# A change to a kernel

A Trainium2 kernel in Tile. Each change is traced through the code before it is run; then its result is given, and at the end why.

## The reference

~~~python
import numpy as np
import jax
import jax.numpy as jnp
def _softmax(x, axis=-1):
    return jax.nn.softmax(x, axis=axis)
def _gelu(x):
    return jax.nn.gelu(x, approximate=True)
def _silu(x):
    return jax.nn.silu(x)
def _sigmoid(x):
    return jax.nn.sigmoid(x)
def _layernorm(x, axis=-1, eps=1e-05):
    m = jnp.mean(x, axis=axis, keepdims=True)
    v = jnp.var(x, axis=axis, keepdims=True)
    return (x - m) / jnp.sqrt(v + eps)
def _scatter_add(tgt, idx, src, axis=0):
    return tgt.at[idx].add(src)
def _segment_sum(src, seg, n):
    return jax.ops.segment_sum(src, seg, n)
kernel_name = 'mk_adaln_d1_jaxref_r8_563a82'
def setup_inputs(seed: int=0):
    np.random.seed(seed)
    _w = jnp.asarray
    def _L0_attn_setup():
        import jax, jax.numpy as jnp
        import numpy as np
        D_HEAD = 64
        MASK_FILL = -1000000.0
        key = jax.random.key(seed)
        ks = jax.random.split(key, 5)
        batch, seq, d_model, n_heads, d_head = (4, 256, 128, 16, D_HEAD)
        bound_qkv = float(np.sqrt(6.0 / (d_model + n_heads * d_head)))
        bound_out = float(np.sqrt(6.0 / (d_head + n_heads * d_model)))
        return {'resid': jax.random.normal(ks[0], (batch, seq, d_model), dtype=jnp.float32), 'W_Q': jax.random.uniform(ks[1], (d_model, n_heads, d_head), jnp.float32, -bound_qkv, bound_qkv), 'W_K': jax.random.uniform(ks[2], (d_model, n_heads, d_head), jnp.float32, -bound_qkv, bound_qkv), 'W_V': jax.random.uniform(ks[3], (d_model, n_heads, d_head), jnp.float32, -bound_qkv, bound_qkv), 'W_out': jax.random.uniform(ks[4], (d_head, n_heads, d_model), jnp.float32, -bound_out, bound_out), 'b_out': jnp.zeros((d_model,), dtype=jnp.float32)}
    _L0_attn_in = _L0_attn_setup()
    def _L0_ffn_setup():
        import jax, jax.numpy as jnp
        import numpy as np
        from jax import lax
        D = 128
        H = 512
        E = 8
        TOPK = 2
        key = jax.random.key(seed)
        ks = jax.random.split(key, 7)
        s = 0.02
        return {'x': jax.random.normal(ks[0], (2, 256, D), dtype=jnp.float32), 'W1': jax.random.normal(ks[1], (E, D, H), dtype=jnp.float32) * s, 'b1': jnp.zeros((E, H), dtype=jnp.float32), 'W2': jax.random.normal(ks[2], (E, H, D), dtype=jnp.float32) * s, 'b2': jnp.zeros((E, D), dtype=jnp.float32), 'Wr': jax.random.normal(ks[3], (D, E), dtype=jnp.float32) * s, 'br': jnp.zeros((E,), dtype=jnp.float32)}
    _L0_ffn_in = _L0_ffn_setup()
    _L0_c = _w((lambda *s: np.random.randn(*s).astype(np.float32) * 0.05)(16, 128))
    _L0_wmod = _w((lambda *s: np.random.randn(*s).astype(np.float32) * 0.05)(128, 6 * 128) * 128 ** (-0.5))
    _d = {'L0_attn_resid': _L0_attn_in['resid'], 'L0_attn_W_Q': _L0_attn_in['W_Q'], 'L0_attn_W_K': _L0_attn_in['W_K'], 'L0_attn_W_V': _L0_attn_in['W_V'], 'L0_attn_W_out': _L0_attn_in['W_out'], 'L0_attn_b_out': _L0_attn_in['b_out'], 'L0_ffn_W1': _L0_ffn_in['W1'], 'L0_ffn_b1': _L0_ffn_in['b1'], 'L0_ffn_W2': _L0_ffn_in['W2'], 'L0_ffn_b2': _L0_ffn_in['b2'], 'L0_ffn_Wr': _L0_ffn_in['Wr'], 'L0_ffn_br': _L0_ffn_in['br'], 'L0_c': _L0_c, 'L0_wmod': _L0_wmod}
    _x0 = _d['L0_attn_resid']
    _d['L0_attn_resid'] = jax.random.normal(jax.random.fold_in(jax.random.key(seed), 1), (16, 512, 128), dtype=_x0.dtype)
    del _x0
    return _d
def reference(L0_attn_resid, L0_attn_W_Q, L0_attn_W_K, L0_attn_W_V, L0_attn_W_out, L0_attn_b_out, L0_ffn_W1, L0_ffn_b1, L0_ffn_W2, L0_ffn_b2, L0_ffn_Wr, L0_ffn_br, L0_c, L0_wmod):
    def _L0_attn_ref(resid, W_Q, W_K, W_V, W_out, b_out):
        import jax, jax.numpy as jnp
        import numpy as np
        D_HEAD = 64
        MASK_FILL = -1000000.0
        seq = resid.shape[1]
        d_head = W_Q.shape[-1]
        q = jnp.einsum('bsd,dhk->bshk', resid, W_Q)
        k = jnp.einsum('bsd,dhk->bshk', resid, W_K)
        v = jnp.einsum('bsd,dhk->bshk', resid, W_V)
        scores = jnp.einsum('bqhk,bkhd->bhqd', q, k.astype(q.dtype)) if False else jnp.einsum('bqhc,bshc->bhqs', q, k)
        scores = scores / jnp.sqrt(jnp.asarray(d_head, dtype=scores.dtype))
        causal_mask = jnp.triu(jnp.ones((seq, seq), dtype=bool), k=1)
        scores = jnp.where(causal_mask, MASK_FILL, scores)
        probs = jax.nn.softmax(scores, axis=-1)
        z = jnp.einsum('bhqs,bshc->bqhc', probs, v)
        out = jnp.einsum('bqhc,chd->bqd', z, W_out) + b_out
        return out
    def _L0_ffn_ref(x, W1, b1, W2, b2, Wr, br):
        import jax, jax.numpy as jnp
        import numpy as np
        from jax import lax
        D = 128
        H = 512
        E = 8
        TOPK = 2
        B, S, _ = x.shape
        xf = x.reshape(-1, D)
        logits = xf @ Wr + br
        topv, _ = lax.top_k(logits, TOPK)
        thresh = topv[:, TOPK - 1:TOPK]
        masked = jnp.where(logits >= thresh, logits, -jnp.inf)
        weights = jax.nn.softmax(masked, axis=-1)
        h = jax.nn.gelu(jnp.einsum('td,edh->eth', xf, W1) + b1[:, None, :], approximate=False)
        expert_out = jnp.einsum('eth,ehd->etd', h, W2) + b2[:, None, :]
        out = jnp.einsum('etd,te->td', expert_out, weights)
        return out.reshape(B, S, D)
    x = L0_attn_resid
    mod = (_silu(L0_c) @ L0_wmod).reshape(L0_c.shape[0], 6, 1, -1)
    sa, ca, ga, sb, cb, gb = (mod[:, 0], mod[:, 1], mod[:, 2], mod[:, 3], mod[:, 4], mod[:, 5])
    ga = (2 * (ga >= 0) - 1) * jnp.maximum(jnp.abs(ga), 0.25)
    gb = (2 * (gb >= 0) - 1) * jnp.maximum(jnp.abs(gb), 0.25)
    h = _layernorm(x, axis=-1) * (1 + ca) + sa
    x = x + ga * _L0_attn_ref(h, L0_attn_W_Q, L0_attn_W_K, L0_attn_W_V, L0_attn_W_out, L0_attn_b_out)
    h = _layernorm(x, axis=-1) * (1 + cb) + sb
    x = x + gb * _L0_ffn_ref(h, L0_ffn_W1, L0_ffn_b1, L0_ffn_W2, L0_ffn_b2, L0_ffn_Wr, L0_ffn_br)
    return x
_drawn_inputs = setup_inputs
def setup_inputs(seed=0):
    import zlib
    import numpy as np
    out = dict(_drawn_inputs(seed))
    spreads = {'L0_attn_b_out': (0.0, 0.338),
     'L0_ffn_b1': (0.0, 0.8),
     'L0_ffn_b2': (0.0, 0.487),
     'L0_ffn_br': (0.0, 0.46)}
    factors = {'L0_attn_W_Q': 8.0,
     'L0_attn_W_K': 8.0,
     'L0_attn_W_V': 4.134,
     'L0_attn_W_out': 4.081,
     'L0_ffn_W1': 5.97,
     'L0_ffn_W2': 5.39,
     'L0_ffn_Wr': 3.655}
    for name, (base, spread) in spreads.items():
        noise = np.random.default_rng([zlib.crc32(name.encode()), seed]).standard_normal(out[name].shape)
        drawn = base * np.exp(spread * noise) if base else spread * noise
        out[name] = jnp.asarray(drawn.astype(out[name].dtype))
    for name, factor in factors.items():
        out[name] = (out[name] * factor).astype(out[name].dtype)
    return out
~~~

## The kernel

This version passes the check below. Parts that the changes do not touch are left out, as marked.

~~~python
from contextlib import ExitStack
import concourse.bass as bass
import concourse.tile as tile
from concourse import mybir
from concourse._compat import with_exitstack
from concourse.bass import ts
from concourse.masks import make_causal_mask, make_identity
FP = mybir.dt.float32
I32 = mybir.dt.int32
AF = mybir.ActivationFunctionType
ALU = mybir.AluOpType
AX = mybir.AxisListType
P = 128
EPS = 1e-5
MASKED = -1e30
@with_exitstack
def kernel_body(
    ctx: ExitStack,
    tc: tile.TileContext,
    resid: bass.AP,
    w_q: bass.AP,
    w_k: bass.AP,
# ... lines 23 to 34 left out
):
    nc = tc.nc
    B, S, D = resid.shape
    NH, DH = w_q.shape[1:]
    E, _, HID = w1.shape
    assert D == P and 2 * DH == P and S == 512 and NH == 16 and E == 8
    NT = S // P
    NP = NH // 2
    VH = 2 if NH * DH > 512 else 1
    VW = NH * DH // VH
    NHC = HID // P
    DENSE = B - 1
    GROUPS = [list(range(0, B // 2)), list(range(B // 2, DENSE))]
    GROUP_OF = {b: g for g, members in enumerate(GROUPS) for b in members}
    TT = 256
    C = TT // P
    GT = [len(members) * NT for members in GROUPS]
    NST = [2 * n * P // TT + E - 1 for n in GT]
    ROWW = HID + NHC * D + D + NHC
    QSCALE = 1.0 / float(DH) ** 0.5
    const = ctx.enter_context(tc.tile_pool(name="const", bufs=1))
    work = ctx.enter_context(tc.tile_pool(name="work", bufs=2))
    small = ctx.enter_context(tc.tile_pool(name="small", bufs=3))
    ring = ctx.enter_context(tc.tile_pool(name="ring", bufs=4, space=bass.MemoryType.PSUM))
    def banks(name):
        return ring.tile([P, 2, 512], FP, tag="ring", name=name)
    def bank(name):
        return banks(name)[:, 0, :]
    rt = ctx.enter_context(tc.tile_pool(name="rt", bufs=1))
    dram = ctx.enter_context(tc.tile_pool(name="dram", bufs=1, space=bass.MemoryType.DRAM))
    ET = mybir.EngineType
    in_order = tc.manual_schedule(engines={ET.PE, ET.DVE, ET.Activation, ET.SP})
    in_order.__enter__()
    class Pinned:
        last, free = None, []
        def behind(self, ins, others):
            for other in others:
                tc.add_manual_dep(
                    ins,
                    other.name,
                    mybir.DependencyInfo(mybir.DependencyClass.NoSync, mybir.DependencyReason.DATA),
                    reason="program order",
                )
        def call(self, name, free, *args, **kw):
            made = getattr(nc.gpsimd, name)(*args, **kw)
            self.behind(made.ins, [self.last] if self.last else [])
            if free:
                self.free.append(made.ins)
            else:
                self.behind(made.ins, self.free)
                self.last, self.free = made.ins, []
            return made
        def __getattr__(self, name):
            return lambda *args, **kw: self.call(name, False, *args, **kw)
    gpsimd = Pinned()
    c_sb = const.tile([B, D], FP, name="c_sb")
    nc.sync.dma_start(out=c_sb, in_=c)
    x_tiles = {}
    def load_x(b):
        x = work.tile([P, NT, D], FP, tag="x", name=f"x_{b}", bufs=3)
        nc.sync.dma_start(out=x, in_=resid[b].rearrange("(t p) d -> p t d", p=P))
        x_tiles[b] = x
    load_x(0)
    wmod_sb = work.tile([P, 6, D], FP, tag="pT", name="wmod_sb")
    nc.scalar.dma_start(out=wmod_sb, in_=wmod.rearrange("k (j d) -> k j d", d=D))
    wq_sb = const.tile([P, NH * DH], FP, name="wq_sb")
    nc.scalar.dma_start(out=wq_sb, in_=w_q.rearrange("d h k -> d (h k)"))
    wk_sb = const.tile([P, NH * DH], FP, name="wk_sb")
    nc.sync.dma_start(out=wk_sb, in_=w_k.rearrange("d h k -> d (h k)"))
    wv_sb = const.tile([P, NH * DH], FP, name="wv_sb")
    nc.scalar.dma_start(out=wv_sb, in_=w_v.rearrange("d h k -> d (h k)"))
    load_x(1)
    wo_sb = const.tile([P, NP, D], FP, name="wo_sb")
# ... lines 108 to 110 left out
    bo_sb = const.tile([P, D], FP, name="bo_sb")
    nc.gpsimd.dma_start(out=bo_sb, in_=b_out.partition_broadcast(P))
    br_sb = const.tile([P, E], FP, name="br_sb")
    nc.gpsimd.dma_start(out=br_sb, in_=b_r.partition_broadcast(P))
    wr_sb = const.tile([P, E], FP, name="wr_sb")
    nc.gpsimd.dma_start(out=wr_sb, in_=w_r)
    b1_sb = const.tile([E * NHC, P], FP, name="b1_sb")
    nc.gpsimd.dma_start(out=b1_sb, in_=b1.rearrange("e (k p) -> (e k) p", p=P))
    ident = const.tile([P, P], FP, name="ident")
    make_identity(nc, ident)
    mask = const.tile([P, S], FP, name="mask")
    nc.gpsimd.memset(mask, 0.0)
    make_causal_mask(nc, mask[:, S - P : S], MASKED)
    half = const.tile([P, NT], FP, name="half")
    nc.gpsimd.memset(half, -0.5)
    sg = const.tile([B, D], FP, name="sg")
# ... lines 127 to 132 left out
    scT = const.tile([P, B], FP, name="scT")
# ... lines 134 to 137 left out
    modT = const.tile([P, 2, B], FP, name="modT")
# ... lines 139 to 143 left out
    graw = const.tile([B, 2 * D], FP, name="graw")
    nc.vector.tensor_copy(graw, ps[:B, : 2 * D])
    gneg = work.tile([B, 2 * D], FP, tag="o", name="gneg")
    nc.vector.tensor_scalar_mul(gneg, graw, -1.0)
    gate = const.tile([B, 2 * D], FP, name="gate")
# ... lines 149 to 155 left out
    shift_scale = const.tile([B, 2 * D], FP, name="shift_scale")
    nc.vector.tensor_copy(shift_scale, ps[:B, : 2 * D])
    nc.vector.tensor_scalar_add(shift_scale[:, D:], shift_scale[:, D:], 1.0)
    def gate_rows(b, k, name):
        ps = bank(f"ps_{name}_{b}")
        nc.tensor.matmul(ps[:, :D], ident[:B, b : b + 1].to_broadcast([B, P]), gate[:, k * D : (k + 1) * D], start=True, stop=True)
        g = small.tile([P, D], FP, tag="gate", name=f"{name}_{b}", bufs=2)
        nc.vector.tensor_copy(g, ps[:, :D])
        return g
    ps = bank("ps_b1")
    nc.tensor.transpose(ps[:, : E * NHC], b1_sb, ident[: E * NHC, : E * NHC])
    b1T = const.tile([P, E * NHC], FP, name="b1T")
    nc.vector.tensor_copy(b1T, ps[:, : E * NHC])
    wall = dram.tile([E * P, ROWW], FP, name="wall")
    zero = const.tile([P, 2 * D], FP, name="zero")
    nc.gpsimd.memset(zero, 0.0)
    hs = [dram.tile([NST[g] * TT, D], FP, name=f"hs_{g}") for g in range(len(GROUPS))]
    ys = [dram.tile([NST[g] * TT, D], FP, name=f"ys_{g}") for g in range(len(GROUPS))]
    def lay_out():
        nc.sync.dma_start(out=wall[:, :HID], in_=w1.rearrange("e d h -> (e d) h"))
        for k in range(NHC):
            nc.sync.dma_start(
                out=wall[:, HID + k * D : HID + (k + 1) * D].rearrange("(e p) d -> e p d", p=P),
                in_=w2[:, k * P : (k + 1) * P, :],
            )
        nc.sync.dma_start(
            out=wall[:, HID + NHC * D : HID + NHC * D + D].rearrange("(e p) d -> e p d", p=P),
            in_=b2.unsqueeze(1).to_broadcast([E, P, D]),
        )
        nc.sync.dma_start(
            out=wall[:, ROWW - NHC :].rearrange("(e p) k -> p e k", p=P),
            in_=b1T.rearrange("p (e k) -> p e k", k=NHC),
        )
        for g in range(len(GROUPS)):
            nc.sync.dma_start(
                out=hs[g].rearrange("(s p c) d -> p s (c d)", p=P, c=C),
                in_=zero.unsqueeze(1).to_broadcast([P, NST[g], 2 * D]),
            )
    after = const.tile([P, P], FP, name="after")
# ... lines 195 to 199 left out
    ones = const.tile([P, P], FP, name="ones")
    nc.gpsimd.memset(ones, 1.0)
    full_tiles = [n * P // TT for n in GT]
    tile_rows = const.tile([P, max(full_tiles)], FP, name="tile_rows")
    nc.gpsimd.iota(tile_rows, pattern=[[TT, max(full_tiles)]], base=0, channel_multiplier=0,
                   allow_small_or_imprecise_dtypes=True)
    slot_no = const.tile([P, max(NST)], FP, name="slot_no")
    nc.gpsimd.iota(slot_no, pattern=[[1, max(NST)]], base=0, channel_multiplier=0,
                   allow_small_or_imprecise_dtypes=True)
    part_no = const.tile([P, 1], FP, name="part_no")
# ... lines 210 to 213 left out
    def layernorm(b, which):
        x = x_tiles[b]
        n = f"{b}_{which}"
        st = small.tile([P, NT, nc.vector.BN_STATS_DIM], FP, tag="st", name=f"st_{n}", bufs=2)
        mv = small.tile([P, NT, nc.vector.BN_AGGR_DIM], FP, tag="mv", name=f"mv_{n}", bufs=2)
        for t in range(NT):
            nc.vector.bn_stats(out=st[:, t, :], in_=x[:, t, :])
            nc.vector.bn_aggr(out=mv[:, t, :], in_=st[:, t, :])
        rstd = small.tile([P, NT], FP, tag="rstd", name=f"rstd_{n}", bufs=2)
        nc.vector.tensor_scalar_add(rstd, mv[:, :, 1], EPS)
        gpsimd.tensor_tensor(rstd, rstd, half, ALU.pow)
        xn = work.tile([P, NT, D], FP, tag="xn", name=f"xn_{n}")
        xn_tiles[b, which] = (xn, mv, rstd)
    def normalise(b, which):
        xn, mv, rstd = xn_tiles[b, which]
        for t in range(NT):
            nc.vector.tensor_scalar(
                xn[:, t, :], x_tiles[b][:, t, :], mv[:, t, 0:1], rstd[:, t : t + 1], ALU.subtract, ALU.mult
            )
    def transposed(b, hT):
        xn, _, _ = xn_tiles.pop((b, 0))
        ps = bank(f"ps_hT_{b}")
        for t in range(NT):
            nc.tensor.transpose(ps[:, ts(t, P)], xn[:, t, :], ident)
        nc.scalar.activation(
            hT, ps, AF.Identity, bias=modT[:, 0, b : b + 1], scale=modT[:, 1, b : b + 1]
        )
    row_tiles = {}
    def modulation_rows(b):
        ps = bank(f"ps_row_{b}")
        nc.tensor.matmul(ps[:, : 2 * D], ident[:B, b : b + 1].to_broadcast([B, P]), shift_scale, start=True, stop=True)
        row = small.tile([P, 2 * D], FP, tag="row", name=f"row_{b}", bufs=2)
        row_tiles[b] = row
        evictions.append(lambda: nc.scalar.copy(row, ps[:, : 2 * D]))
    h2 = {}
    h2_rows = {b: dram.tile([S, D], FP, name=f"h2_rows_{b}") for b in range(B)}
    x_rows = {b: dram.tile([S, D], FP, name=f"x_rows_{b}") for b in range(DENSE)}
    def in_rows(a):
        return a.rearrange("(t p) d -> p t d", p=P)
    def second_norm(b):
        x = x_tiles[b]
        _, mv, rstd = xn_tiles[b, 1]
        xn, _, _ = xn_tiles.pop((b, 1))
        row = row_tiles.pop(b)
        off = small.tile([P, NT], FP, tag="off", name=f"off_{b}", bufs=2)
        nc.vector.scalar_tensor_tensor(off, mv[:, :, 0], -1.0, rstd, ALU.mult, ALU.mult)
        for t in range(NT):
            gpsimd.tensor_scalar(
                xn[:, t, :], x[:, t, :], rstd[:, t : t + 1], off[:, t : t + 1], ALU.mult, ALU.add
            )
        full = [P, NT, D]
        gpsimd.tensor_tensor(xn, xn, row[:, D:].unsqueeze(1).to_broadcast(full), ALU.mult)
        gpsimd.tensor_tensor(xn, xn, row[:, :D].unsqueeze(1).to_broadcast(full), ALU.add)
        h2[b] = xn
        if b != DENSE:
            nc.sync.dma_start(out=in_rows(x_rows[b]), in_=x)
        nc.sync.dma_start(out=in_rows(h2_rows[b]), in_=xn)
# ... lines 271 to 276 left out
    def project_qk(b, n):
        ps = banks(f"ps_qk_{b}_{n}")
        nc.tensor.matmul(ps[:, 0, :], wq_sb[:, ts(n, P)], hT1[b], start=True, stop=True)
        nc.tensor.matmul(ps[:, 1, :], wk_sb[:, ts(n, P)], hT1[b], start=True, stop=True)
        qk = work.tile([P, 2, S], FP, tag="qk", name=f"qk_{b}_{n}")
        qk_tiles[b, n] = qk
        evictions.append(lambda: nc.scalar.copy(qk, ps))
    def project_v(b, vh, half_of):
        if half_of == 0:
            v_tiles[b, vh] = work.tile([P, NT, VW], FP, tag="v", name=f"v_{b}_{vh}")
        v = v_tiles[b, vh]
        ps = banks(f"ps_v_{b}_{vh}_{half_of}")
        for k in range(2):
            t = 2 * half_of + k
            nc.tensor.matmul(ps[:, k, :], hT1[b][:, ts(t, P)], wv_sb[:, ts(vh, VW)], start=True, stop=True)
        evictions.append(lambda: nc.scalar.copy(v[:, 2 * half_of : 2 * half_of + 2, :], ps))
    def evict():
        while evictions:
            evictions.pop(0)()
    def scores(b, n, tiles):
        qk = qk_tiles[b, n]
        ps = banks(f"sc_{b}_{n}_{tiles[0]}")
        at = {}
# ... lines 300 to 309 left out
        p = work.tile([P, 2, off], FP, tag=f"p_{tiles[0]}", name=f"p_{b}_{n}_{tiles[0]}")
        den = small.tile([P, len(tiles), 2], FP, tag=f"den_{tiles[0]}", name=f"den_{b}_{n}_{tiles[0]}")
# ... lines 312 to 314 left out
    def masked_max(b, n, tiles, got):
        ps, p, _, at = got
        nmax = small.tile([P, len(tiles), 2], FP, tag=f"nmax_{tiles[0]}", name=f"nmax_{b}_{n}_{tiles[0]}")
# ... lines 318 to 331 left out
        return nmax
    def exps(tiles, got, nmax):
        _, p, den, at = got
        for k, i in enumerate(tiles):
            for j in range(2):
                r = slice(at[i], at[i] + (i + 1) * P)
                nc.scalar.activation(
                    p[:, j, r], p[:, j, r], AF.Exp, bias=nmax[:, k, j : j + 1], scale=-1.0,
                    accum_out=den[:, k, j : j + 1],
                )
    def divide(b, n, tiles, got):
        _, p, den, at = got
        rden = small.tile([P, len(tiles), 2], FP, tag=f"rden_{tiles[0]}", name=f"rden_{b}_{n}_{tiles[0]}")
        nc.vector.reciprocal(rden, den)
        for k, i in enumerate(tiles):
            for j in range(2):
                r = slice(at[i], at[i] + (i + 1) * P)
                gpsimd.tensor_scalar(p[:, j, r], p[:, j, r], rden[:, k, j : j + 1], 1.0, ALU.mult, ALU.mult)
    def transposes(b, n, tiles):
        if tiles[0] == 0:
            pT_tiles[b, n] = work.tile([P, 2, NT, S], FP, tag="pT", name=f"pT_{b}_{n}")
        pT = pT_tiles[b, n]
# ... lines 354 to 365 left out
        def copy():
            for i, off in copies:
                nc.vector.tensor_copy(
                    pT[:, :, : i + 1, ts(i, P)],
                    ps[:, :, off : off + (i + 1) * P].rearrange("p j (t q) -> p j t q", q=P),
                )
        return copy
    def z(b, n):
        v, pT = v_tiles[b, n // (NP // VH)], pT_tiles.pop((b, n))
# ... lines 375 to 385 left out
        zT = work.tile([P, S], FP, tag="zT", name=f"zT_{b}_{n}", bufs=NP + 2)
        nc.scalar.copy(zT, ps)
        zT_tiles[b, n] = zT
    def attend(cur, prev, nxt, first=(), middle=(), last=()):
        if cur:
            a = scores(*cur, (0, 1))
            c = scores(*cur, (2,))
            a_max = masked_max(*cur, (0, 1), a)
            exps((0, 1), a, a_max)
            c_max = masked_max(*cur, (2,), c)
            exps((2,), c, c_max)
        for task in first:
            task()
        if prev:
            copy = transposes(*prev, (3,))
        if nxt:
            project_qk(*nxt)
        if prev:
            copy()
        if cur:
            divide(*cur, (0, 1), a)
            divide(*cur, (2,), c)
        evict()
        if cur:
            d = scores(*cur, (3,))
            d_max = masked_max(*cur, (3,), d)
            exps((3,), d, d_max)
        if prev:
            z(*prev)
        for task in middle:
            task()
        if cur:
            copy = transposes(*cur, (0, 1))
            divide(*cur, (3,), d)
            copy()
            transposes(*cur, (2,))()
        for task in last:
            task()
    hT2 = {}
    attn_out = {}
    def project_out(b, half_of):
        if half_of == 0:
            attn_out[b] = bank(f"ps_o_{b}")
        ps = attn_out[b]
        for t in range(2 * half_of, 2 * half_of + 2):
            for n in range(NP):
                nc.tensor.matmul(
                    ps[:, ts(t, D)],
                    zT_tiles[b, n][:, ts(t, P)],
                    wo_sb[:, n, :],
                    start=(n == 0),
                    stop=(n == NP - 1),
                )
    def attended(b):
        x = x_tiles[b]
        ga = gate_rows(b, 0, "ga")
        o = work.tile([P, NT, D], FP, tag="o", name=f"o_{b}")
        ps3 = attn_out.pop(b).rearrange("p (t d) -> p t d", d=D)
        nc.vector.tensor_tensor(o, ps3, bo_sb.unsqueeze(1).to_broadcast([P, NT, D]), ALU.add)
        gpsimd.tensor_tensor(o, o, ga.unsqueeze(1).to_broadcast([P, NT, D]), ALU.mult)
        gpsimd.tensor_tensor(x, x, o, ALU.add)
    logit_banks = {}
    def logits(b):
        ps = bank(f"ps_r_{b}")
        for t in range(NT):
            nc.tensor.matmul(ps[:, ts(t, E)], hT2[b][:, ts(t, P)], wr_sb, start=True, stop=True)
        logit_banks[b] = ps
    most = const.tile([P, 1], FP, name="most")
    nc.vector.memset(most, 0.0)
    class Group:
        def __init__(self, g, tiles):
            self.wt = rt.tile([P, tiles, E], FP, tag="wt", name=f"wt_{g}")
            self.sel = rt.tile([P, tiles, E], FP, tag="sel", name=f"sel_{g}")
            self.more = rt.tile([P, tiles, E], FP, tag=f"more_{g}", name=f"more_{g}")
    groups = {}
    dense_wt = const.tile([P, NT, E], FP, name="dense_wt")
    def weights(b):
        ps = logit_banks.pop(b)
        lg = small.tile([P, NT, E], FP, tag="lg", name=f"lg_{b}", bufs=2)
        top = small.tile([P, NT, 8], FP, tag="top", name=f"top_{b}", bufs=2)
        den = small.tile([P, NT], FP, tag="rd", name=f"rd_{b}", bufs=2)
# ... lines 467 to 487 left out
    def first_layer_norm(b):
        layernorm(b, 0)
    def first_hT(b):
        hT1[b] = work.tile([P, S], FP, tag="hT1", name=f"hT1_{b}")
        transposed(b, hT1[b])
    def second_hT(b):
        hT2[b] = work.tile([P, S], FP, tag="hT2", name=f"hT2_{b}", bufs=1)
        ps = bank(f"ps_hT2_{b}")
        for t in range(NT):
            nc.tensor.transpose(ps[:, ts(t, P)], h2[b][:, t, :], ident)
        evictions.append(lambda: nc.scalar.copy(hT2[b], ps))
    def starting(b):
        return [
            lambda: first_layer_norm(b),
            lambda: normalise(b, 0),
            lambda: first_hT(b),
            lambda: project_v(b, 0, 0),
            lambda: project_v(b, 0, 1),
        ]
    def finishing(b):
        return [
            lambda: project_out(b, 0),
            lambda: (project_out(b, 1), attended(b)),
            lambda: modulation_rows(b),
            lambda: layernorm(b, 1),
            lambda: second_norm(b),
            lambda: second_hT(b),
            lambda: logits(b),
            lambda: weights(b),
        ]
    def route(g):
        G, gt, nst = groups[g], GT[g], NST[g]
        wt, sel = G.wt, G.sel
        full = [P, gt, E]
        def tmp(name):
            return rt.tile([P, gt, E], FP, tag=name, name=f"{name}_{g}")
        nth, nth2 = tmp("nth"), tmp("nth2")
        src, dst = sel, nth
        for step in (1, 2, 4):
            nc.vector.tensor_copy(dst[:, :, :step], src[:, :, :step])
            nc.vector.tensor_tensor(dst[:, :, step:], src[:, :, step:], src[:, :, : E - step], ALU.add)
            src, dst = dst, (nth2 if dst is nth else nth)
        nth = src
        first, second = tmp("first"), tmp("second")
        nc.vector.scalar_tensor_tensor(first, nth, 1.0, sel, ALU.is_equal, ALU.mult)
        nc.vector.scalar_tensor_tensor(second, nth, 2.0, sel, ALU.is_equal, ALU.mult)
        nc.vector.scalar_tensor_tensor(G.more, nth, 2.0, wt, ALU.is_gt, ALU.mult)
        any_more = rt.tile([P, 1], FP, tag="any_more", name=f"any_more_{g}")
        nc.vector.tensor_reduce(any_more, G.more.rearrange("p t e -> p (t e)"), AX.X, ALU.max)
        nc.vector.tensor_max(most, most, any_more)
        two, pos = nth, dst
        nc.vector.tensor_tensor(two, first, second, ALU.add)
        flat = two.rearrange("p t e -> p (t e)")
        ps = banks(f"ps_count_{g}")
        ps_before, ps_all = ps[:, 0, :], ps[:, 1, :]
        nc.tensor.matmul(ps_before[:, : gt * E], after, flat, start=True, stop=True)
        nc.tensor.matmul(ps_all[:, : gt * E], ones, flat, start=True, stop=True)
        yield
        carry = rt.tile([P, E, gt], FP, tag="carry", name=f"carry_{g}")
# ... lines 547 to 549 left out
        tot = rt.tile([P, E, gt], FP, tag="tot", name=f"tot_{g}")
        nc.vector.tensor_copy(tot, ps_all[:, : gt * E].rearrange("p (t e) -> p e t", e=E))
        upto = rt.tile([P, E, gt], FP, tag="upto", name=f"upto_{g}")
# ... lines 553 to 561 left out
        need = rt.tile([P, E, full_tiles[g]], FP, tag="need", name=f"need_{g}")
# ... lines 563 to 569 left out
        tiles_of = rt.tile([P, E], FP, tag="tiles_of", name=f"tiles_of_{g}")
        nc.vector.tensor_reduce(tiles_of, need, AX.X, ALU.add)
        end = rt.tile([P, E], FP, tag="end", name=f"end_{g}")
        nc.vector.tensor_tensor_scan(end, ones[:, :E], tiles_of, 0.0, ALU.mult, ALU.add)
        past = rt.tile([P, nst, E], FP, tag="past", name=f"past_{g}")
# ... lines 575 to 581 left out
        expert = rt.tile([P, nst], FP, tag="expert", name=f"expert_{g}")
        nc.vector.tensor_reduce(expert, past, AX.X, ALU.add)
        nc.vector.tensor_scalar(expert, expert, float(E - 1), float(P), ALU.min, ALU.mult)
        G.rows_of = rt.tile([P, nst], I32, tag=f"rows_of_{g}", name=f"rows_of_{g}")
        nc.vector.tensor_tensor(G.rows_of, expert, part_no.to_broadcast([P, nst]), ALU.add)
        yield
        start = rt.tile([P, E], FP, tag="start", name=f"start_{g}")
        nc.vector.tensor_tensor(start, end, tiles_of, ALU.subtract)
        nc.vector.tensor_scalar_mul(start, start, float(TT))
        nc.vector.tensor_tensor(upto, upto, tot, ALU.subtract)
        nc.vector.tensor_tensor(upto, upto, start.unsqueeze(2).to_broadcast([P, E, gt]), ALU.add)
        nc.vector.tensor_tensor(
# ... lines 594 to 598 left out
        G.slot = rt.tile([P, 2, gt], I32, tag="slot", name=f"slot_{g}", bufs=2)
        G.weight = rt.tile([P, 2, gt], FP, tag="weight", name=f"weight_{g}", bufs=2)
        slot = rt.tile([P, 2, gt], FP, tag="slotf", name=f"slotf_{g}")
        for r, chosen in enumerate((first, second)):
            nc.vector.tensor_tensor(two, pos, chosen, ALU.mult)
            nc.vector.tensor_reduce(slot[:, r, :], two, AX.X, ALU.add)
            nc.vector.tensor_tensor(two, wt, chosen, ALU.mult)
            nc.vector.tensor_reduce(G.weight[:, r, :], two, AX.X, ALU.add)
            if r == 0:
                yield
        nc.vector.tensor_copy(G.slot, slot)
    def scattering(g):
        G = groups[g]
        rows = {}
        def load(b):
            rows[b] = work.tile([P, NT, D], FP, tag="rows", name=f"rows_{b}")
            nc.sync.dma_start(out=rows[b], in_=in_rows(h2_rows[b]))
        def send(b, t, r):
            i = (b - GROUPS[g][0]) * NT + t
            ins = gpsimd.call(
                "indirect_dma_start",
                True,
                out=hs[g],
                out_offset=bass.IndirectOffsetOnAxis(ap=G.slot[:, r, i : i + 1], axis=0),
                in_=rows[b][:, t, :],
                in_offset=None,
            )
            tc.declare_no_dep(ins.ins, group=f"scatter_{g}", reason="rows of their own")
            tc.add_to_no_dep_group(f"scatter_{g}", ins.ins)
        load(GROUPS[g][0])
        for b in GROUPS[g]:
            for t in range(NT):
                for r in range(2):
                    if t == 1 and r == 1 and b + 1 in GROUPS[g]:
                        load(b + 1)
                    send(b, t, r)
                    yield
    def slot_weights(g, s):
        wts = work.tile([P, ROWW], FP, tag="wexp", name=f"wexp_{g}_{s}", bufs=3)
        gpsimd.indirect_dma_start(
            out=wts,
            out_offset=None,
            in_=wall,
            in_offset=bass.IndirectOffsetOnAxis(ap=groups[g].rows_of[:, s : s + 1], axis=0),
        )
        return wts
    def slot_load(g, s):
        h = work.tile([P, C, D], FP, tag="hrow", name=f"hrow_{g}_{s}", bufs=3)
        nc.sync.dma_start(out=h, in_=hs[g][s * TT : (s + 1) * TT, :].rearrange("(c p) d -> p c d", p=P))
        return h
    def slot_rows(g, s, h):
        ps = bank(f"ps_hs_{g}_{s}")
        for c in range(C):
            nc.tensor.transpose(ps[:, ts(c, P)], h[:, c, :], ident)
        hT = work.tile([P, TT], FP, tag="hsT", name=f"hsT_{g}_{s}", bufs=2)
        nc.vector.tensor_copy(hT, ps[:, :TT])
        return hT
    def slot_hidden(g, s, wts, hT):
        hid = work.tile([P, NHC, TT], FP, tag="qk", name=f"hid_{g}_{s}")
        ps = banks(f"ps_h_{g}_{s}")
        parts = [ps[:, k // 2, k % 2 * TT : (k % 2 + 1) * TT] for k in range(NHC)]
        for k in range(NHC):
            nc.tensor.matmul(parts[k], wts[:, ts(k, P)], hT, start=True, stop=True)
        for k in range(NHC):
            nc.scalar.activation(
                hid[:, k, :], parts[k], AF.Gelu, bias=wts[:, ROWW - NHC + k : ROWW - NHC + k + 1]
            )
        return hid
    def slot_out(g, s, wts, hid):
        ps = bank(f"ps_e_{g}_{s}")
        for c in range(C):
            for k in range(NHC):
                nc.tensor.matmul(
                    ps[:, ts(c, D)],
                    hid[:, k, ts(c, P)],
                    wts[:, HID + k * D : HID + (k + 1) * D],
                    start=(k == 0),
                    stop=(k == NHC - 1),
                )
        y = work.tile([P, C, D], FP, tag="yrow", name=f"yrow_{g}_{s}", bufs=2)
        nc.vector.tensor_tensor(
            y,
            ps[:, : C * D].rearrange("p (c d) -> p c d", d=D),
            wts[:, HID + NHC * D : HID + NHC * D + D].unsqueeze(1).to_broadcast([P, C, D]),
            ALU.add,
        )
        nc.sync.dma_start(out=ys[g][s * TT : (s + 1) * TT, :].rearrange("(c p) d -> p c d", p=P), in_=y)
    def slots(g):
        rows = {s: slot_load(g, s) for s in range(2)}
        wts = {s: slot_weights(g, s) for s in range(2)}
        hT = {0: slot_rows(g, 0, rows.pop(0))}
        hid = {}
        for s in range(NST[g] + 1):
            if s + 2 < NST[g]:
                rows[s + 2] = slot_load(g, s + 2)
            if s < NST[g]:
                hid[s] = slot_hidden(g, s, wts[s], hT.pop(s))
            if s + 1 < NST[g]:
                hT[s + 1] = slot_rows(g, s + 1, rows.pop(s + 1))
            if s > 0:
                slot_out(g, s - 1, wts.pop(s - 1), hid.pop(s - 1))
            if s + 2 < NST[g]:
                wts[s + 2] = slot_weights(g, s + 2)
            yield
    def combining(g):
        G = groups[g]
        for b in GROUPS[g]:
            x = work.tile([P, NT, D], FP, tag="x", name=f"x2_{b}", bufs=3)
            nc.sync.dma_start(out=x, in_=in_rows(x_rows[b]))
            got = work.tile([P, 2, NT, D], FP, tag="p_3", name=f"got_{b}")
            for t in range(NT):
                i = (b - GROUPS[g][0]) * NT + t
                for r in range(2):
                    gpsimd.indirect_dma_start(
                        out=got[:, r, t, :],
                        out_offset=None,
                        in_=ys[g],
                        in_offset=bass.IndirectOffsetOnAxis(ap=G.slot[:, r, i : i + 1], axis=0),
                    )
                    if (t, r) == (NT - 1, 1):
                        yield lambda b=b, x=x, got=got: combine(g, b, x, got)
                    else:
                        yield None
    def combine(g, b, x, got):
        G = groups[g]
        gb = gate_rows(b, 1, "gb")
        y = work.tile([P, NT, D], FP, tag="o", name=f"y_{b}")
        for t in range(NT):
            i = (b - GROUPS[g][0]) * NT + t
            nc.vector.tensor_scalar_mul(y[:, t, :], got[:, 0, t, :], G.weight[:, 0, i : i + 1])
            nc.vector.scalar_tensor_tensor(
                y[:, t, :], got[:, 1, t, :], G.weight[:, 1, i : i + 1], y[:, t, :], ALU.mult, ALU.add
            )
        nc.vector.tensor_tensor(y, y, gb.unsqueeze(1).to_broadcast([P, NT, D]), ALU.mult)
        nc.vector.tensor_tensor(y, y, x, ALU.add)
        nc.sync.dma_start(out=in_rows(out[b]), in_=y)
    def dense_load(e):
        wts = work.tile([P, ROWW], FP, tag="wexp", name=f"dense_w_{e}", bufs=3)
        nc.sync.dma_start(out=wts, in_=wall[e * P : (e + 1) * P, :])
        return wts
    def dense_hidden(e, wts, hT):
        hid = work.tile([P, NHC, S], FP, tag="v", name=f"dense_hid_{e}")
        for k in range(0, NHC, 2):
            ps = banks(f"ps_dh_{e}_{k}")
            for j in range(2):
                nc.tensor.matmul(ps[:, j, :], wts[:, ts(k + j, P)], hT, start=True, stop=True)
            for j in range(2):
                at = ROWW - NHC + k + j
                nc.scalar.activation(hid[:, k + j, :], ps[:, j, :], AF.Gelu, bias=wts[:, at : at + 1])
        return hid
    def dense_out(e, wts, hid, wt, y):
# ... lines 750 to 759 left out
        o = work.tile([P, NT, D], FP, tag="rows", name=f"dense_o_{e}")
# ... lines 761 to 771 left out
    def dense(b, hT, x, wt):
        gb = gate_rows(b, 1, "gb")
        y = work.tile([P, NT, D], FP, tag="o", name=f"dense_y_{b}")
        nc.vector.memset(y, 0.0)
        wts = {e: dense_load(e) for e in range(2)}
        hid = {}
        for e in range(E + 1):
            if e < E:
                hid[e] = dense_hidden(e, wts[e], hT)
            if e > 0:
                dense_out(e - 1, wts.pop(e - 1), hid.pop(e - 1), wt, y)
            if e + 2 < E:
                wts[e + 2] = dense_load(e + 2)
            yield
        nc.vector.tensor_tensor(y, y, gb.unsqueeze(1).to_broadcast([P, NT, D]), ALU.mult)
        nc.vector.tensor_tensor(y, y, x, ALU.add)
        nc.sync.dma_start(out=in_rows(out[b]), in_=y)
    def dense_rest(b):
        h = work.tile([P, NT, D], FP, tag="xn", name=f"rest_h_{b}")
        nc.sync.dma_start(out=h, in_=in_rows(h2_rows[b]))
        x = work.tile([P, NT, D], FP, tag="x", name=f"rest_x_{b}", bufs=3)
        nc.sync.dma_start(out=x, in_=in_rows(out[b]))
        hT = work.tile([P, S], FP, tag="hT2", name=f"rest_hT_{b}", bufs=1)
# ... lines 795 to 799 left out
        at = (b - GROUPS[g][0]) * NT
        for _ in dense(b, hT, x, groups[g].more[:, at : at + NT, :]):
            pass
    def take(tasks, n):
        for _ in range(n):
            if next(tasks, tasks) is tasks:
                return
# ... lines 807 to 810 left out
    routing = scattered = iter(())
    pairs = [(b, n) for b in range(B) for n in range(NP)]
    for at, (b, n) in enumerate(pairs):
        prev = pairs[at - 1] if at else None
        nxt = pairs[at + 1] if at + 1 < len(pairs) else None
        first, middle, last = [], [], []
        if n == 0 and b + 1 < B and b + 1 not in x_tiles:
            load_x(b + 1)
        if (b, n) == (0, 2):
            lay_out()
        if b + 1 < B:
            ln, norm, hT, v0, v1 = starting(b + 1)
            middle += {1: [ln], 2: [norm]}.get(n, [])
            first += {3: [hT], 5: [v0], 6: [v1]}.get(n, [])
        if n in (1, 2):
            first.append(lambda b=b, n=n: project_v(b, 1, n - 1))
        if b:
            o0, o1, row, ln, norm, hT, lg, wt = finishing(b - 1)
            first += {1: [o0], 2: [o1], 3: [row], 5: [hT], 6: [lg]}.get(n, [])
            middle += {3: [ln], 4: [norm], 6: [wt]}.get(n, [])
            if b - 1 == GROUPS[0][-1] and n == 7:
                routing, scattered = route(0), scattering(0)
        middle.append(lambda: take(routing, 1))
        if groups.get(0) and hasattr(groups[0], "slot") and n not in (2, 3, 4):
            middle.append(lambda: take(scattered, 2))
            last.append(lambda: take(scattered, 2))
        attend((b, n), prev, nxt, first, middle, last)
    take(scattered, 1000)
    attend(None, pairs[-1], None)
    ends = finishing(DENSE)
    ends.pop(0)()
    ends.pop(0)()
    routing = route(1)
    scattered = None
    for at, _ in enumerate(slots(0)):
        evict()
        if at % 2 == 0 and ends:
            ends.pop(0)()
        elif scattered is None:
            if next(routing, routing) is routing:
                scattered = scattering(1)
        else:
            take(scattered, 1 + at % 2)
    take(scattered, 1000)
    combined = combining(0)
    ready = None
    def gather(n):
        nonlocal ready
        for _ in range(n):
            now = next(combined, None)
            if ready is not None:
                ready()
            ready = now
    for at, _ in enumerate(slots(1)):
        gather(2)
    gather(1000 if ready is None else 0)
    for _ in range(2 * GT[0]):
        gather(1)
    combined = combining(1)
    for _ in dense(DENSE, hT2[DENSE], x_tiles[DENSE], dense_wt):
        gather(7)
    for _ in range(2 * GT[1]):
        gather(1)
    in_order.__exit__(None, None, None)
    nc.vector.tensor_scalar(most, most, 0.0, None, ALU.is_gt)
    ps = bank("ps_most")
    nc.tensor.matmul(ps[:, 0:1], ones, most, start=True, stop=True)
    some = const.tile([P, 1], I32, name="some")
    nc.vector.tensor_copy(some, ps[:, 0:1])
# ... lines 880 to 882 left out
_INS = [
# ... lines 884 to 898 left out
_OUTS = [((16, 512, 128), "float32")]
def kernel(**inputs):
# ... lines 901 to 907 left out
    for name in _INS:
        a = _np.ascontiguousarray(inputs[name])
        arrays[f"in_{name}_dram"] = a
        args.append(nc.dram_tensor(f"in_{name}_dram", a.shape, _mybir.dt.from_np(a.dtype), kind="ExternalInput").ap())
    for i, (shape, dtype) in enumerate(_OUTS):
        dt = _mybir.dt.from_np(_np.dtype(dtype))
        args.append(nc.dram_tensor(f"out_{i}_dram", shape, dt, kind="ExternalOutput").ap())
# ... lines 915 to 917 left out
    got = tuple(r.results[0][f"out_{i}_dram"] for i in range(len(_OUTS)))
    return got[0]
~~~

## The check

Each version is built for the chip and then run in the instruction-level simulator with its race detector on. The run must end, and the outputs must be finite and agree with the reference within bounds. A version can fail by a data race, a semaphore race, a deadlock, NaN or inf, wrong values, a read of memory that it has not written, or a refusal by the build. The simulator fills memory that was never written with NaN and refuses most reads of bytes that still belong to an earlier tile. Tile gives a tile its slot at its first write; tiles of one tag take their slots in the order in which the code first writes them, while other ready work may be reordered; a deadlock over slots is found when the kernel is built. The race detector takes semaphore waits and drains, with what follows from them, as order. Queue order serves between TensorE's matmuls and transposes, except in the row-tile case below; on another engine it does not order a compute instruction's write after an earlier compute instruction's read, whatever the distance. It also counts as data races, when nothing orders them, two engines on one PSUM bank and 32-partition quadrant, reads included; two matmuls from different row tiles of one tiling mode into one bank and quadrant; and two Pool instructions in which different Q7 cores both read or both write the same 16 partitions, the cores being counted from each operand's start partition. A wait on an engine's compute instruction covers its earlier compute instructions. Most reads of SBUF or PSUM bytes last written under another tensor's name are refused, padding included.

## Change 1, to the kernel above

~~~diff
--- before.py
+++ after.py
@@ -506,8 +506,7 @@
         ]
     def finishing(b):
         return [
-            lambda: project_out(b, 0),
-            lambda: (project_out(b, 1), attended(b)),
+            lambda: (project_out(b, 0), project_out(b, 1), attended(b)),
             lambda: modulation_rows(b),
             lambda: layernorm(b, 1),
             lambda: second_norm(b),
@@ -528,6 +527,7 @@
             nc.vector.tensor_tensor(dst[:, :, step:], src[:, :, step:], src[:, :, : E - step], ALU.add)
             src, dst = dst, (nth2 if dst is nth else nth)
         nth = src
+        yield
         first, second = tmp("first"), tmp("second")
         nc.vector.scalar_tensor_tensor(first, nth, 1.0, sel, ALU.is_equal, ALU.mult)
         nc.vector.scalar_tensor_tensor(second, nth, 2.0, sel, ALU.is_equal, ALU.mult)
@@ -535,20 +535,22 @@
         any_more = rt.tile([P, 1], FP, tag="any_more", name=f"any_more_{g}")
         nc.vector.tensor_reduce(any_more, G.more.rearrange("p t e -> p (t e)"), AX.X, ALU.max)
         nc.vector.tensor_max(most, most, any_more)
+        yield
         two, pos = nth, dst
         nc.vector.tensor_tensor(two, first, second, ALU.add)
         flat = two.rearrange("p t e -> p (t e)")
+        yield
         ps = banks(f"ps_count_{g}")
         ps_before, ps_all = ps[:, 0, :], ps[:, 1, :]
         nc.tensor.matmul(ps_before[:, : gt * E], after, flat, start=True, stop=True)
         nc.tensor.matmul(ps_all[:, : gt * E], ones, flat, start=True, stop=True)
-        yield
         carry = rt.tile([P, E, gt], FP, tag="carry", name=f"carry_{g}")
         nc.vector.memset(carry, 1.0)
         nc.vector.memset(carry[:, :, 0:1], 0.0)
         carry = carry.rearrange("p e t -> p (e t)")
         tot = rt.tile([P, E, gt], FP, tag="tot", name=f"tot_{g}")
         nc.vector.tensor_copy(tot, ps_all[:, : gt * E].rearrange("p (t e) -> p e t", e=E))
+        yield
         upto = rt.tile([P, E, gt], FP, tag="upto", name=f"upto_{g}")
         nc.vector.tensor_tensor_scan(
             upto.rearrange("p e t -> p (e t)"),
@@ -571,6 +573,7 @@
         nc.vector.tensor_reduce(tiles_of, need, AX.X, ALU.add)
         end = rt.tile([P, E], FP, tag="end", name=f"end_{g}")
         nc.vector.tensor_tensor_scan(end, ones[:, :E], tiles_of, 0.0, ALU.mult, ALU.add)
+        yield
         past = rt.tile([P, nst, E], FP, tag="past", name=f"past_{g}")
         wide = [P, nst, E]
         nc.vector.tensor_tensor(
@@ -581,6 +584,7 @@
         )
         expert = rt.tile([P, nst], FP, tag="expert", name=f"expert_{g}")
         nc.vector.tensor_reduce(expert, past, AX.X, ALU.add)
+        yield
         nc.vector.tensor_scalar(expert, expert, float(E - 1), float(P), ALU.min, ALU.mult)
         G.rows_of = rt.tile([P, nst], I32, tag=f"rows_of_{g}", name=f"rows_of_{g}")
         nc.vector.tensor_tensor(G.rows_of, expert, part_no.to_broadcast([P, nst]), ALU.add)
@@ -590,6 +594,7 @@
         nc.vector.tensor_scalar_mul(start, start, float(TT))
         nc.vector.tensor_tensor(upto, upto, tot, ALU.subtract)
         nc.vector.tensor_tensor(upto, upto, start.unsqueeze(2).to_broadcast([P, E, gt]), ALU.add)
+        yield
         nc.vector.tensor_tensor(
             pos,
             ps_before[:, : gt * E].rearrange("p (t e) -> p t e", e=E),
@@ -604,9 +609,9 @@
             nc.vector.tensor_reduce(slot[:, r, :], two, AX.X, ALU.add)
             nc.vector.tensor_tensor(two, wt, chosen, ALU.mult)
             nc.vector.tensor_reduce(G.weight[:, r, :], two, AX.X, ALU.add)
-            if r == 0:
-                yield
+            yield
         nc.vector.tensor_copy(G.slot, slot)
+        G.routed = True
     def scattering(g):
         G = groups[g]
         rows = {}
@@ -633,15 +638,20 @@
                         load(b + 1)
                     send(b, t, r)
                     yield
-    def slot_weights(g, s):
-        wts = work.tile([P, ROWW], FP, tag="wexp", name=f"wexp_{g}_{s}", bufs=3)
-        gpsimd.indirect_dma_start(
-            out=wts,
-            out_offset=None,
-            in_=wall,
-            in_offset=bass.IndirectOffsetOnAxis(ap=groups[g].rows_of[:, s : s + 1], axis=0),
-        )
-        return wts
+    blocks = {}
+    def weight_block(k):
+        blocks[k] = work.tile([P, 3, ROWW], FP, tag="pT", name=f"wexp_{k}")
+        for j in range(3):
+            if 3 * k + j < len(TILES):
+                g, s = TILES[3 * k + j]
+                gpsimd.indirect_dma_start(
+                    out=blocks[k][:, j, :],
+                    out_offset=None,
+                    in_=wall,
+                    in_offset=bass.IndirectOffsetOnAxis(ap=groups[g].rows_of[:, s : s + 1], axis=0),
+                )
+    def slot_weights(k):
+        return blocks[k // 3][:, k % 3, :]
     def slot_load(g, s):
         h = work.tile([P, C, D], FP, tag="hrow", name=f"hrow_{g}_{s}", bufs=3)
         nc.sync.dma_start(out=h, in_=hs[g][s * TT : (s + 1) * TT, :].rearrange("(c p) d -> p c d", p=P))
@@ -654,7 +664,7 @@
         nc.vector.tensor_copy(hT, ps[:, :TT])
         return hT
     def slot_hidden(g, s, wts, hT):
-        hid = work.tile([P, NHC, TT], FP, tag="qk", name=f"hid_{g}_{s}")
+        hid = work.tile([P, NHC, TT], FP, tag="p_3", name=f"hid_{g}_{s}")
         ps = banks(f"ps_h_{g}_{s}")
         parts = [ps[:, k // 2, k % 2 * TT : (k % 2 + 1) * TT] for k in range(NHC)]
         for k in range(NHC):
@@ -683,29 +693,30 @@
             ALU.add,
         )
         nc.sync.dma_start(out=ys[g][s * TT : (s + 1) * TT, :].rearrange("(c p) d -> p c d", p=P), in_=y)
-    def slots(g):
-        rows = {s: slot_load(g, s) for s in range(2)}
-        wts = {s: slot_weights(g, s) for s in range(2)}
-        hT = {0: slot_rows(g, 0, rows.pop(0))}
+    TILES = [(g, s) for g in range(len(GROUPS)) for s in range(NST[g])]
+    def slots():
+        n = len(TILES)
+        rows = {k: slot_load(*TILES[k]) for k in range(2)}
+        hT = {0: slot_rows(*TILES[0], rows.pop(0))}
         hid = {}
-        for s in range(NST[g] + 1):
-            if s + 2 < NST[g]:
-                rows[s + 2] = slot_load(g, s + 2)
-            if s < NST[g]:
-                hid[s] = slot_hidden(g, s, wts[s], hT.pop(s))
-            if s + 1 < NST[g]:
-                hT[s + 1] = slot_rows(g, s + 1, rows.pop(s + 1))
-            if s > 0:
-                slot_out(g, s - 1, wts.pop(s - 1), hid.pop(s - 1))
-            if s + 2 < NST[g]:
-                wts[s + 2] = slot_weights(g, s + 2)
-            yield
+        for k in range(n + 1):
+            if k + 2 < n:
+                rows[k + 2] = slot_load(*TILES[k + 2])
+            if k < n:
+                hid[k] = slot_hidden(*TILES[k], slot_weights(k), hT.pop(k))
+            if k + 1 < n:
+                hT[k + 1] = slot_rows(*TILES[k + 1], rows.pop(k + 1))
+            if k > 0:
+                slot_out(*TILES[k - 1], slot_weights(k - 1), hid.pop(k - 1))
+            if k % 3 == 0 and k > 0 and k + 3 < n:
+                weight_block(k // 3 + 1)
+            yield k
     def combining(g):
         G = groups[g]
         for b in GROUPS[g]:
             x = work.tile([P, NT, D], FP, tag="x", name=f"x2_{b}", bufs=3)
             nc.sync.dma_start(out=x, in_=in_rows(x_rows[b]))
-            got = work.tile([P, 2, NT, D], FP, tag="p_3", name=f"got_{b}")
+            got = work.tile([P, 2, NT, D], FP, tag="got", name=f"got_{b}")
             for t in range(NT):
                 i = (b - GROUPS[g][0]) * NT + t
                 for r in range(2):
@@ -733,7 +744,7 @@
         nc.vector.tensor_tensor(y, y, x, ALU.add)
         nc.sync.dma_start(out=in_rows(out[b]), in_=y)
     def dense_load(e):
-        wts = work.tile([P, ROWW], FP, tag="wexp", name=f"dense_w_{e}", bufs=3)
+        wts = work.tile([P, ROWW], FP, tag="qk", name=f"dense_w_{e}")
         nc.sync.dma_start(out=wts, in_=wall[e * P : (e + 1) * P, :])
         return wts
     def dense_hidden(e, wts, hT):
@@ -820,57 +831,64 @@
             lay_out()
         if b + 1 < B:
             ln, norm, hT, v0, v1 = starting(b + 1)
-            middle += {1: [ln], 2: [norm]}.get(n, [])
-            first += {3: [hT], 5: [v0], 6: [v1]}.get(n, [])
+            middle += {1: [ln], 3: [norm]}.get(n, [])
+            first += {5: [hT], 6: [v0], 7: [v1]}.get(n, [])
         if n in (1, 2):
             first.append(lambda b=b, n=n: project_v(b, 1, n - 1))
         if b:
-            o0, o1, row, ln, norm, hT, lg, wt = finishing(b - 1)
-            first += {1: [o0], 2: [o1], 3: [row], 5: [hT], 6: [lg]}.get(n, [])
-            middle += {3: [ln], 4: [norm], 6: [wt]}.get(n, [])
-            if b - 1 == GROUPS[0][-1] and n == 7:
-                routing, scattered = route(0), scattering(0)
+            o, row, ln, norm, hT, lg, wt = finishing(b - 1)
+            first += {1: [o], 2: [row], 4: [hT], 5: [lg]}.get(n, [])
+            middle += {2: [ln], 5: [wt]}.get(n, [])
+            last += {2: [norm]}.get(n, [])
+            for g, members in enumerate(GROUPS):
+                if b - 1 == members[-1] and n == 6:
+                    routing = route(g)
+                    if g == 0:
+                        scattered = scattering(g)
         middle.append(lambda: take(routing, 1))
-        if groups.get(0) and hasattr(groups[0], "slot") and n not in (2, 3, 4):
-            middle.append(lambda: take(scattered, 2))
+        last.append(lambda: take(routing, 1))
+        if 0 in groups and hasattr(groups[0], "routed") and n not in (1, 2):
+            middle.append(lambda: take(scattered, 1))
             last.append(lambda: take(scattered, 2))
         attend((b, n), prev, nxt, first, middle, last)
     take(scattered, 1000)
+    weight_block(0)
     attend(None, pairs[-1], None)
     ends = finishing(DENSE)
     ends.pop(0)()
-    ends.pop(0)()
-    routing = route(1)
-    scattered = None
-    for at, _ in enumerate(slots(0)):
-        evict()
-        if at % 2 == 0 and ends:
-            ends.pop(0)()
-        elif scattered is None:
-            if next(routing, routing) is routing:
-                scattered = scattering(1)
-        else:
-            take(scattered, 1 + at % 2)
-    take(scattered, 1000)
-    combined = combining(0)
-    ready = None
+    ready = []
     def gather(n):
-        nonlocal ready
         for _ in range(n):
             now = next(combined, None)
-            if ready is not None:
-                ready()
-            ready = now
-    for at, _ in enumerate(slots(1)):
-        gather(2)
-    gather(1000 if ready is None else 0)
-    for _ in range(2 * GT[0]):
-        gather(1)
+            ready.append(now)
+            if len(ready) > 6:
+                now = ready.pop(0)
+                if now is not None:
+                    now()
+    for at in slots():
+        evict()
+        if at == 0:
+            weight_block(1)
+        take(routing, 2)
+        if hasattr(groups[1], "routed"):
+            if at < NST[0]:
+                if at % 2 == 1 and ends:
+                    ends.pop(0)()
+                if at == 2:
+                    scattered = scattering(1)
+                if at >= 2:
+                    take(scattered, 2)
+            if at == NST[0] - 1:
+                take(scattered, 1000)
+            if at == NST[0]:
+                combined = combining(0)
+            if at >= NST[0]:
+                gather(2)
+    gather(2 * NT * len(GROUPS[0]))
     combined = combining(1)
     for _ in dense(DENSE, hT2[DENSE], x_tiles[DENSE], dense_wt):
         gather(7)
-    for _ in range(2 * GT[1]):
-        gather(1)
+    gather(2 * GT[1])
     in_order.__exit__(None, None, None)
     nc.vector.tensor_scalar(most, most, 0.0, None, ALU.is_gt)
     ps = bank("ps_most")
~~~

### Trace

1. Diff, hunk by hunk.
 - `finishing`: both `project_out` halves and `attended` become one task (seven tasks, not eight); ring banks `ps_o`, `ps_ga`.
 - `route`: yields added or moved; `ps_count` stays live over more of them; every `r` now yields; `G.routed = True` at the end.
 - `slot_weights`: replaced by `weight_block(k)`, three gathers into a `pT` tile `[P, 3, ROWW]`.
 - `slot_hidden`: `hid` moves from tag `qk` to `p_3`.
 - `slots`: one generator over `TILES` of both groups.
 - `combining`: `got` takes its own tag.
 - `dense_load`: weights move from `wexp` to `qk`.
 - Main loop: task positions shift; routing is taken twice per `attend`; scattering waits for `routed`.
 - Tail: `weight_block(0)`, a six-deep `ready` list, and a gated schedule inside `for at in slots()`.

2. Constants. NT=4, NP=8, DENSE=15, groups 0..7 and 8..14, GT=[32, 28], NST=[39, 35], so `TILES` has 74 entries. ROWW = 512+512+128+4 = 1156.

3. Space. Does the new layout grow? `wexp` goes, 3 x 4640 = 13920 B (4624 padded to a multiple of 32). `got` adds 2 x 4096 = 8192 B. The `qk` slot grows from 4096 to 4640 B (4624 padded to a multiple of 32), twice, so 1088 B. A `pT` slot is 16384 B and a block needs 13872 B. `hid` has 1024 words, as a full `p_3` tile has for its 512 columns. The net change is a decrease of 4640 B.

4. Merged `finishing` and shifted tasks. At n=1, `project_out` reads `zT_{b-1,0..7}`; the last is written by `z(b-1,7)` in the middle of (b,0), which is earlier. The row is evicted at n=2 before `second_norm` runs in that trip's `last`; `layernorm(b-1,1)` is in its `middle`. `second_hT` at n=4 follows, its eviction runs in that `attend`, and `logits` at n=5 reads `hT2`. `weights` comes in the middle of n=5, before `route` at n=6. For the next batch, hT is made at n=5, before `project_v` at 6 and 7 and `project_qk` for (b+1,0) at 7. `v_{b+1,0}` is first written at n=6, when `z(b,3)` at n=4 has finished with the older slot. These orders hold.

5. Does the long-lived `ps_count` starve the four ring slots? For group 0 it is written at take 4, in the last of (8,7), and last read at take 10, in the last of (9,2). At (9,2) the other holders are `ps_v`, `ps_row`, the tile-3 transposes, then `ps_qk`. `ps_qk` wants a fifth slot, but the eviction of `ps_v` on ScalarE and `copy()` on VectorE both precede, on their own engines, anything that needs `ps_qk`. They can run while TensorE waits, so a slot comes free. No cycle appears in the printed lines.

6. Group 0 tags `wt` and `sel` have one buffer. `route(0)` makes takes 1, 2 at (8,6), 3, 4 at (8,7), 5, 6 at (9,0), 7, 8 at (9,1), 9, 10 at (9,2), and 11, 12 at (9,3). `weights(8)` first writes group 1's tiles at (9,5), after the last read of group 0's. That closes the reuse.

7. Weight blocks. Block 0 takes the slot of `pT_15_6`, released by `z(15,6)` in trip (15,7). Block 1 takes that of `pT_15_7`, released by the final `attend`. At k=3, block 2 reuses block 0 after `slot_out` of tile 2 in the same trip. At k=36, block 13 covers tiles 39..41 of group 1 and needs `groups[1].rows_of`. The last is k=69, block 24 with tiles 72 and 73; its third part is never read. Each block precedes its readers.

8. Is group 1's scatter issued before its rows are loaded? `hs[1]` is loaded from k=37 (`TILES[39]`). The only creator of its scatter is `if at == 2: scattered = scattering(1)`, nested under `if hasattr(groups[1], "routed")`. The value of `routed` at trip 2 therefore decides.

9. Count the yields of the new `route`: after `nth = src` (1), after `tensor_max` (2), after `flat` (3), after the `tot` copy (4), after the `upto` scan (5), after the `end` scan (6), after the `expert` reduce (7), after `rows_of` (8), after the second `upto` add (9), after r=0 (10), after r=1 (11). `G.routed = True` runs only on the twelfth `next`. The left-out `route` lines are the middles of calls or shown again by the hunks; a further yield there would only make it later.

10. Count the takes for group 1. `routing = route(1)` is set at b=15, n=6. Middle and last of (15,6) make 1, 2; those of (15,7) make 3, 4. The `attend(None, ...)` call has no tasks. In the tail, `take(routing, 2)` precedes the test: at=0 makes 5, 6; at=1 makes 7, 8; at=2 makes 9, 10. The generator then stands at its tenth yield, and the attribute is missing.

11. At at=2 the whole gated block is skipped. At at=3 take 12 sets `routed`, but `at == 2` is past and never returns. `scattered` still names `scattering(0)`, exhausted before the tail. Every later `take(scattered, 2)`, and the 1000 at at=38, returns at once. No scatter for group 1 is ever issued.

12. What does group 1 then read? `lay_out` writes zeros into all of `hs[1]` through `zero.unsqueeze(1)`, under that tensor's own name, so the load is neither unwritten nor NaN. Experts run on zero rows: gelu(b1), W2, plus b2. `G.slot` and `G.weight` are complete at at=3, so `combining(1)` gathers valid rows of `ys[1]`, finite but independent of the tokens.

13. Can anything else restore them? The sent rows would come only from `scattering(1)`. `dense_rest` is called in left-out lines; its printed body uses `more`, the weights of experts beyond the second, and would not restore the first two. Batches 8..14 lose the token-dependent expert part, with W1 and W2 scaled by over five, and |gb| is at least 0.25.

14. Remaining tail. `ends` pops its six items at at=3, 5, ..., 13. `combining(0)` starts at at=39, after tile 38's `slot_out` in that trip's body. Its 64 entries and the six-deep list are drained by the 36 x 2 gathers and `gather(64)`. `combining(1)` has 56 entries against 63 plus 56 takes, so all `combine` calls run. `x` has three slots for `x_15` and two combining tiles; `combine` of one batch precedes the load two batches later.

15. Weighing. Ring and `pT` reuse close on the orders in steps 5 and 7. The missed `at == 2` trigger is a build-time count, certain on every schedule, and leaves batches 8..14 finite and wrong. The forecast is wrong values.

Verdict before the run: it gives wrong values (chance of passing: 4 in 100).

### Result

The version gave wrong values.

~~~text
output 0 (16, 512, 128): relative error 1.300e-01 (under 2e-2 is asked for); farthest at (9, 141, 41): -3.106536865234375 for -5.318650722503662
~~~

## Trying a fix

Step 11 found this fault. The farthest element, (9, 141, 41), lies in batch 9 of group 1, and 1.300e-01 against 2e-2 fits experts fed zero rows. The repair must create `scattering(1)` on the first trip that finds `routed`, whatever its number.

~~~diff
--- before.py
+++ after.py
@@ -857,4 +857,5 @@
     ends = finishing(DENSE)
     ends.pop(0)()
+    scattered = None
     ready = []
     def gather(n):
@@ -875,5 +876,5 @@
                 if at % 2 == 1 and ends:
                     ends.pop(0)()
-                if at == 2:
+                if scattered is None:
                     scattered = scattering(1)
                 if at >= 2:
~~~

`scattered` is None when the tail starts, so trip 3 creates `scattering(1)`. Its 56 sends, two a trip, end at trip 30, before trip 37 loads `TILES[39]`. The `rows` tag keeps two slots, and each load waits only for earlier sends, so no tile space is added and no slot cycle appears. The new risk is these sends interleaving with the weight gathers and the `ends` work on Pool, or a value fault that zero rows hid. Both seem small. Chance of passing: 89 in 100.

The patched version passed the check.

The pass confirms that the missing scatter was the fault and that zero rows hid no failing one; the patched version was not run on a chip. The patch cures it and gives up nothing of the change. By the printed lines `if at == 3:` would serve too, but it is tied to the count, and a further yield in the left-out lines 563 to 569 could make it miss as well; it was not run. "each load waits only for earlier sends" is false: it also waits for the store into `h2_rows[b]`.

## Why change 1 failed

The deciding rule, that Python emits an instruction only when its line runs, comes from the code. Before the change, `elif scattered is None:` with `if next(routing, routing) is routing:` created the scatter whenever routing ended, on whatever trip that was. A chip would be harmed as well, because the program lacks the instructions.

The trace in hindsight. A clause of step 9 about the left-out lines is false, without effect on the outcome. Steps 9 to 11 decided it.

Step 9 says that the left-out `route` lines are the middles of calls or shown again by the hunks. Lines 563 to 569 are neither: they follow the finished statement that makes `need`, and no hunk prints them. More yields there would only delay the flag, as the step says. Step 13 also leans on unseen calls of `dense_rest`.

The patched version's pass clears the doubts of steps 5 and 7 over ring and `pT` slots, since the patch leaves those lines alone.

To carry over. When yields are added to a generator that is advanced a fixed number of times per trip, recount the `next` calls before its completion flag. Check that no equality test on the trip index sits behind that flag and can be passed before the flag is set.
